# Dependency tracking of the expert-output scatters into the DRAM row buffer in `experts`

A Trainium2 kernel in Tile, reviewed for correctness before it was run.

## The reference

~~~python
import numpy as np
import jax
import jax.numpy as jnp
def _softmax(x, axis=-1):
    return jax.nn.softmax(x, axis=axis)
def _gelu(x):
    return jax.nn.gelu(x, approximate=True)
def _silu(x):
    return jax.nn.silu(x)
def _sigmoid(x):
    return jax.nn.sigmoid(x)
def _layernorm(x, axis=-1, eps=1e-05):
    m = jnp.mean(x, axis=axis, keepdims=True)
    v = jnp.var(x, axis=axis, keepdims=True)
    return (x - m) / jnp.sqrt(v + eps)
def _scatter_add(tgt, idx, src, axis=0):
    return tgt.at[idx].add(src)
def _segment_sum(src, seg, n):
    return jax.ops.segment_sum(src, seg, n)
kernel_name = 'mk_macaron_d1_jaxref_r8_0ca6c4'
def setup_inputs(seed: int=0):
    np.random.seed(seed)
    _w = jnp.asarray
    def _L0_attn_setup():
        import jax, jax.numpy as jnp
        import numpy as np
        B, S, H = (8, 512, 128)
        WIN = 128
        TOPK = max(1, int(WIN * 0.25))
        EPS = 1e-05
        NEG_SLOPE = 0.01
        key = jax.random.key(seed)
        ks = jax.random.split(key, 8)
        w_scale = 1.0 / np.sqrt(H)
        return {'x': jax.random.normal(ks[0], (B, S, H), jnp.float32), 'Wq': jax.random.uniform(ks[1], (H, H), jnp.float32, -w_scale, w_scale), 'bq': jax.random.uniform(ks[2], (H,), jnp.float32, -w_scale, w_scale), 'Wk': jax.random.uniform(ks[3], (H, H), jnp.float32, -w_scale, w_scale), 'bk': jax.random.uniform(ks[4], (H,), jnp.float32, -w_scale, w_scale), 'Wv': jax.random.uniform(ks[5], (H, H), jnp.float32, -w_scale, w_scale), 'bv': jax.random.uniform(ks[6], (H,), jnp.float32, -w_scale, w_scale), 'gamma': jnp.ones((H,), jnp.float32), 'beta': jnp.zeros((H,), jnp.float32)}
    _L0_attn_in = _L0_attn_setup()
    def _L0_ffn_setup():
        import jax, jax.numpy as jnp
        import numpy as np
        LN_EPS = 1e-05
        def _swiglu(h, w_gate_up, w_down):
            gu = h @ w_gate_up.T
            gate, up = jnp.split(gu, 2, axis=-1)
            return jax.nn.silu(gate) * up @ w_down.T
        key = jax.random.key(seed)
        ks = jax.random.split(key, 6)
        d_model, d_ff, E = (128, 512, 8)
        shared_d_ff = d_ff // 4
        routed_d_ff = d_ff - shared_d_ff
        B, S = (4, 256)
        x = jax.random.normal(ks[0], (B, S, d_model), dtype=jnp.float32)
        ln_gamma = jnp.ones((d_model,), jnp.float32)
        ln_beta = jnp.zeros((d_model,), jnp.float32)
        router_w = jax.random.normal(ks[1], (E, d_model), jnp.float32) * 0.02
        gate_up_w = jax.random.normal(ks[2], (E, 2 * routed_d_ff, d_model), jnp.float32) * (1.0 / np.sqrt(d_model))
        down_w = jax.random.normal(ks[3], (E, d_model, routed_d_ff), jnp.float32) * (1.0 / np.sqrt(routed_d_ff))
        shared_gate_up_w = jax.random.normal(ks[4], (2 * shared_d_ff, d_model), jnp.float32) * (1.0 / np.sqrt(d_model))
        shared_down_w = jax.random.normal(ks[5], (d_model, shared_d_ff), jnp.float32) * (1.0 / np.sqrt(shared_d_ff))
        return dict(x=x, ln_gamma=ln_gamma, ln_beta=ln_beta, router_w=router_w, gate_up_w=gate_up_w, down_w=down_w, shared_gate_up_w=shared_gate_up_w, shared_down_w=shared_down_w)
    _L0_ffn_in = _L0_ffn_setup()
    _d = {'L0_attn_x': _L0_attn_in['x'], 'L0_attn_Wq': _L0_attn_in['Wq'], 'L0_attn_bq': _L0_attn_in['bq'], 'L0_attn_Wk': _L0_attn_in['Wk'], 'L0_attn_bk': _L0_attn_in['bk'], 'L0_attn_Wv': _L0_attn_in['Wv'], 'L0_attn_bv': _L0_attn_in['bv'], 'L0_attn_gamma': _L0_attn_in['gamma'], 'L0_attn_beta': _L0_attn_in['beta'], 'L0_ffn_ln_gamma': _L0_ffn_in['ln_gamma'], 'L0_ffn_ln_beta': _L0_ffn_in['ln_beta'], 'L0_ffn_router_w': _L0_ffn_in['router_w'], 'L0_ffn_gate_up_w': _L0_ffn_in['gate_up_w'], 'L0_ffn_down_w': _L0_ffn_in['down_w'], 'L0_ffn_shared_gate_up_w': _L0_ffn_in['shared_gate_up_w'], 'L0_ffn_shared_down_w': _L0_ffn_in['shared_down_w']}
    _x0 = _d['L0_attn_x']
    _d['L0_attn_x'] = jax.random.normal(jax.random.fold_in(jax.random.key(seed), 1), (8, 512, 128), dtype=_x0.dtype)
    del _x0
    return _d
def reference(L0_attn_x, L0_attn_Wq, L0_attn_bq, L0_attn_Wk, L0_attn_bk, L0_attn_Wv, L0_attn_bv, L0_attn_gamma, L0_attn_beta, L0_ffn_ln_gamma, L0_ffn_ln_beta, L0_ffn_router_w, L0_ffn_gate_up_w, L0_ffn_down_w, L0_ffn_shared_gate_up_w, L0_ffn_shared_down_w):
    def _L0_attn_ref(x, Wq, bq, Wk, bk, Wv, bv, gamma, beta):
        import jax, jax.numpy as jnp
        import numpy as np
        B, S, H = (8, 512, 128)
        WIN = 128
        TOPK = max(1, int(WIN * 0.25))
        EPS = 1e-05
        NEG_SLOPE = 0.01
        b, s, h = x.shape
        nw = s // WIN
        xw = x.reshape(b, nw, WIN, h)
        q = jnp.einsum('bnwh,oh->bnwo', xw, Wq) + bq
        k = jnp.einsum('bnwh,oh->bnwo', xw, Wk) + bk
        v = jnp.einsum('bnwh,oh->bnwo', xw, Wv) + bv
        scores = jnp.einsum('bnqh,bnkh->bnqk', q, k) / np.float32(np.sqrt(H))
        _, top_idx = jax.lax.top_k(scores, TOPK)
        mask = jnp.put_along_axis(jnp.zeros(scores.shape, bool), top_idx, True, axis=-1, inplace=False)
        masked = jnp.where(mask, scores, -jnp.inf)
        masked = masked - jnp.max(masked, axis=-1, keepdims=True)
        attn = jax.nn.softmax(masked, axis=-1)
        out = jnp.einsum('bnqk,bnkh->bnqh', attn, v).reshape(b, s, h)
        out = jnp.where(out >= 0, out, NEG_SLOPE * out)
        r = out + x
        mu = jnp.mean(r, axis=-1, keepdims=True)
        var = jnp.var(r, axis=-1, keepdims=True)
        return (r - mu) / jnp.sqrt(var + EPS) * gamma + beta
    def _L0_ffn_ref(x, ln_gamma, ln_beta, router_w, gate_up_w, down_w, shared_gate_up_w, shared_down_w):
        import jax, jax.numpy as jnp
        import numpy as np
        LN_EPS = 1e-05
        def _swiglu(h, w_gate_up, w_down):
            gu = h @ w_gate_up.T
            gate, up = jnp.split(gu, 2, axis=-1)
            return jax.nn.silu(gate) * up @ w_down.T
        B, S, D = x.shape
        E = router_w.shape[0]
        top_k = 2
        xt = x.reshape(-1, D)
        mu = jnp.mean(xt, axis=-1, keepdims=True)
        var = jnp.mean(jnp.square(xt - mu), axis=-1, keepdims=True)
        normed = (xt - mu) * jax.lax.rsqrt(var + LN_EPS) * ln_gamma + ln_beta
        logits = normed.astype(jnp.float32) @ router_w.T
        probs = jax.nn.softmax(logits, axis=-1)
        top_v, top_i = jax.lax.top_k(probs, top_k)
        gates = jax.nn.softmax(top_v, axis=-1)
        comb = jnp.sum(jax.nn.one_hot(top_i, E, dtype=gates.dtype) * gates[..., None], axis=1)
        out = jnp.zeros_like(normed)
        for e in range(E):
            y = _swiglu(normed, gate_up_w[e], down_w[e])
            out = out + comb[:, e, None] * y
        out = out + _swiglu(normed, shared_gate_up_w, shared_down_w)
        return out.reshape(B, S, D)
    x = L0_attn_x
    x = x + 0.5 * _L0_ffn_ref(_layernorm(x, axis=-1), L0_ffn_ln_gamma, L0_ffn_ln_beta, L0_ffn_router_w, L0_ffn_gate_up_w, L0_ffn_down_w, L0_ffn_shared_gate_up_w, L0_ffn_shared_down_w)
    x = x + _L0_attn_ref(_layernorm(x, axis=-1), L0_attn_Wq, L0_attn_bq, L0_attn_Wk, L0_attn_bk, L0_attn_Wv, L0_attn_bv, L0_attn_gamma, L0_attn_beta)
    x = x + 0.5 * _L0_ffn_ref(_layernorm(x, axis=-1), L0_ffn_ln_gamma, L0_ffn_ln_beta, L0_ffn_router_w, L0_ffn_gate_up_w, L0_ffn_down_w, L0_ffn_shared_gate_up_w, L0_ffn_shared_down_w)
    return x
_drawn_inputs = setup_inputs
def setup_inputs(seed=0):
    import zlib
    import numpy as np
    out = dict(_drawn_inputs(seed))
    spreads = {'L0_attn_gamma': (1.0, 0.2),
     'L0_attn_beta': (0.0, 0.1),
     'L0_ffn_ln_gamma': (1.0, 0.2),
     'L0_ffn_ln_beta': (0.0, 0.1)}
    factors = {'L0_attn_bq': 4.704, 'L0_attn_bk': 8.0}
    for name, (base, spread) in spreads.items():
        noise = np.random.default_rng([zlib.crc32(name.encode()), seed]).standard_normal(out[name].shape)
        drawn = base * np.exp(spread * noise) if base else spread * noise
        out[name] = jnp.asarray(drawn.astype(out[name].dtype))
    for name, factor in factors.items():
        out[name] = (out[name] * factor).astype(out[name].dtype)
    return out
~~~

## The kernel before

This version passed the check below.

~~~python
from contextlib import ExitStack
import concourse.bass as bass
import concourse.tile as tile
from concourse import mybir
from concourse.masks import make_identity
from concourse._compat import with_exitstack
F32 = mybir.dt.float32
F16 = mybir.dt.float16
U32 = mybir.dt.uint32
I32 = mybir.dt.int32
AF = mybir.ActivationFunctionType
ALU = mybir.AluOpType
AX = mybir.AxisListType
P = 128
H = 128
NB = 8
W = 4
NE = 8
NF = 3
FF = NF * P
EW = 3 * FF
TOPK = 32
EPS = 1e-5
NEG_SLOPE = 0.01
TINY = 2.0**-126
TAKEN = -3.0e38
NG = 2
GB = NB // NG
GW = GB * W
GT = GW * P
NT = 2 * GT // P + NE - 1
NTP = (NT + 3) // 4 * 4
CH = 4
LAG = 0
EACH = 3
LEAD = 0
@with_exitstack
def kernel_body(
    ctx: ExitStack,
    tc: tile.TileContext,
    x: bass.AP,
    wqkvT: bass.AP,
    bqk: bass.AP,
    bv: bass.AP,
    attn_gamma: bass.AP,
    attn_beta: bass.AP,
    ffn_gb: bass.AP,
    router_wT: bass.AP,
    expert_w: bass.AP,
    sh_gate_upT: bass.AP,
    sh_downT: bass.AP,
    out: bass.AP,
):
    nc = tc.nc
    x_t = x.rearrange("b (w p) h -> b p w h", p=P)
    out_t = out.rearrange("b (w p) h -> b p w h", p=P)
    const = ctx.enter_context(tc.tile_pool(name="const", bufs=1))
    wts = ctx.enter_context(tc.tile_pool(name="wts", bufs=1))
    xpool = ctx.enter_context(tc.tile_pool(name="xpool", bufs=NB))
    grp = ctx.enter_context(tc.tile_pool(name="grp", bufs=2))
    one = ctx.enter_context(tc.tile_pool(name="one", bufs=1))
    front = ctx.enter_context(tc.tile_pool(name="front", bufs=GB))
    attn = ctx.enter_context(tc.tile_pool(name="attn", bufs=GB))
    work = ctx.enter_context(tc.tile_pool(name="work", bufs=2))
    small = ctx.enter_context(tc.tile_pool(name="small", bufs=2 * GB))
    hid = ctx.enter_context(tc.tile_pool(name="hid", bufs=3))
    gat = ctx.enter_context(tc.tile_pool(name="gat", bufs=4))
    ps_gu = ctx.enter_context(tc.tile_pool(name="ps_gu", bufs=3, space=bass.MemoryType.PSUM))
    ps_t = ctx.enter_context(tc.tile_pool(name="ps_t", bufs=1, space=bass.MemoryType.PSUM))
    ps_y = ctx.enter_context(tc.tile_pool(name="ps_y", bufs=1, space=bass.MemoryType.PSUM))
    ps_m = ctx.enter_context(tc.tile_pool(name="ps_m", bufs=3, space=bass.MemoryType.PSUM))
    dram = ctx.enter_context(tc.tile_pool(name="dram", bufs=1, space=bass.MemoryType.DRAM))
    xs = [xpool.tile([P, W, H], F32, tag="x", name=f"x_{b}") for b in range(NB)]
    for b in range(GB):
        nc.sync.dma_start(xs[b], x_t[b])
    gb = const.tile([P, 2], F32, tag="gb", name="gb")
    nc.sync.dma_start(gb, ffn_gb)
    rwT = const.tile([P, NE], F32, tag="rwT", name="rwT")
    nc.sync.dma_start(rwT, router_wT)
    gus = wts.tile([P, 2, P], F32, tag="gus", name="gu_sh")
    nc.sync.dma_start(gus, sh_gate_upT.rearrange("h (c f) -> h c f", f=P))
    dns = wts.tile([P, H], F32, tag="dns", name="dn_sh")
    nc.sync.dma_start(dns, sh_downT)
    for b in range(GB, NB):
        nc.sync.dma_start(xs[b], x_t[b])
    ew = wts.tile([P, NE * EW], F32, tag="ew", name="ew")
    for e in range(NE):
        nc.sync.dma_start(ew[:, e * EW : (e + 1) * EW], expert_w[e])
    wqkv = const.tile([P, 3, H], F32, tag="wqkv", name="wqkv")
    nc.sync.dma_start(wqkv, wqkvT.rearrange("t h o -> h t o"))
    bqk_sb = const.tile([P, 2], F32, tag="bqk", name="bqk_sb")
    nc.sync.dma_start(bqk_sb, bqk)
    bv_sb = const.tile([P, 1, H], F32, tag="bv", name="bv_sb")
    nc.sync.dma_start(bv_sb[:, 0, :], bv.to_broadcast([P, H]))
    ga_sb = const.tile([P, 1, H], F32, tag="ga", name="ga_sb")
    nc.sync.dma_start(ga_sb[:, 0, :], attn_gamma.to_broadcast([P, H]))
    be_sb = const.tile([P, 1, H], F32, tag="be", name="be_sb")
    nc.sync.dma_start(be_sb[:, 0, :], attn_beta.to_broadcast([P, H]))
    ident = const.tile([P, P], F32, tag="ident", name="ident")
    make_identity(nc, ident)
    mhalf = const.tile([P, GW], F32, tag="mhalf", name="mhalf")
    nc.gpsimd.memset(mhalf, -0.5)
    ones = const.tile([P, P], F32, tag="ones", name="ones")
    nc.gpsimd.memset(ones, 1.0)
    before = const.tile([P, P], F32, tag="before", name="before")
    nc.gpsimd.memset(before, 1.0)
    nc.gpsimd.affine_select(
        before, before, [[1, P]], ALU.is_gt, 0.0, base=0, channel_multiplier=-1
    )
    tri = const.tile([P, NE, NE], F32, tag="tri", name="tri")
    nc.gpsimd.memset(tri, 1.0)
    nc.gpsimd.affine_select(
        tri, tri, [[1, NE], [-1, NE]], ALU.is_ge, 0.0, base=0, channel_multiplier=0
    )
    zero = const.tile([1, H], F32, tag="zero", name="zero")
    nc.gpsimd.memset(zero, 0.0)
    def iota(name, shape, pattern, base=0, channel_multiplier=0, dtype=F32):
        t = const.tile(shape, dtype, tag=name, name=name)
        nc.gpsimd.iota(
            t, pattern, base=base, channel_multiplier=channel_multiplier,
            allow_small_or_imprecise_dtypes=True,
        )
        return t
    rev8 = iota("rev8", [P, 1, NE], [[0, 1], [-1, NE]], base=NE)
    lane = iota("lane", [P, 1, P], [[0, 1], [1, P]])
    tno = iota("tno", [P, 1, NTP], [[0, 1], [1, NTP]])
    fills = iota("fills", [P, 1, GW], [[0, 1], [P, GW]])
    toks = const.tile([P, 2, GW, 1], F16, tag="toks", name="toks")
    for k in range(2):
        sign = 1 - 2 * k
        nc.gpsimd.iota(
            toks[:, k], [[sign * P, GW], [0, 1]], base=sign, channel_multiplier=sign,
            allow_small_or_imprecise_dtypes=True,
        )
    PAD = GW // 2
    csum = []
    for i in range(2):
        t = const.tile([P, PAD + GW, NE], F32, tag=f"cs{i}", name=f"csum_{i}")
        nc.gpsimd.memset(t[:, 0:PAD, :], 0.0)
        csum.append(t)
    def stats(src, name):
        st = small.tile([P, W, 6], F32, tag="st", name=f"st{name}")
        mv = small.tile([P, W, 2], F32, tag="mv", name=f"mv{name}")
        for w in range(W):
            nc.vector.bn_stats(st[:, w, :], src[:, w, :])
        for w in range(W):
            nc.vector.bn_aggr(mv[:, w, :], st[:, w, :])
        return mv
    def scales(mv, name, factor=1.0, eps=EPS):
        ve = small.tile([P, W], F32, tag="ve", name=f"ve{name}")
        nc.gpsimd.tensor_scalar(ve, mv[:, :, 1], factor, eps, ALU.mult, ALU.add)
        rstd = small.tile([P, W], F32, tag="rstd", name=f"rstd{name}")
        nc.gpsimd.tensor_tensor(rstd, ve, mhalf[:, 0:W], ALU.pow)
        return rstd
    def shifts(mv, rstd, name):
        nb = small.tile([P, W], F32, tag="nb", name=f"nb{name}")
        nc.vector.scalar_tensor_tensor(nb, mv[:, :, 0], -1.0, rstd, ALU.mult, ALU.mult)
        return nb
    def normalize(dst, src, mv, rstd):
        for w in range(W):
            nc.vector.tensor_scalar(
                dst[:, w, :], src[:, w, :], mv[:, w, 0:1], rstd[:, w : w + 1],
                ALU.subtract, ALU.mult,
            )
    def normalize_act(dst, src, rstd, nb):
        for w in range(W):
            nc.scalar.activation(
                dst[:, w, :], src[:, w, :], AF.Identity,
                bias=nb[:, w : w + 1], scale=rstd[:, w : w + 1],
            )
    def transposed(src, name, n=W):
        tp = ps_m.tile([P, W, P], F32, tag="m", name=name)
        for w in range(n):
            nc.tensor.transpose(tp[:, w, :], src[:, w, :], ident)
        return tp
    routed = {}
    class Routing:
        pass
    def begin(key, g):
        r = routed[key, g] = Routing()
        r.rows = dram.tile([1 + GT, H], F32, tag=f"n{key}{g}", name=f"rows_{key}_{g}")
        r.ys = dram.tile([1 + 2 * GT, H], F32, tag=f"y{key}{g}", name=f"ys_{key}_{g}")
        nc.sync.dma_start(r.rows[0:1, :], zero)
        r.lgs = grp.tile([P, GW, NE], F32, tag="lgs", name=f"lgs_{key}_{g}")
        r.nT = {}
    def norm(key, b, on_act):
        g, i = divmod(b, GB)
        r = routed[key, g]
        xb = xs[b]
        nm = f"_{key}_{b}"
        mv = stats(xb, nm)
        yield
        rstd = scales(mv, nm, 1.0 + EPS, EPS * EPS)
        n = front.tile([P, W, H], F32, tag="n1", name=f"n1_{key}_{b}")
        if on_act:
            normalize_act(n, xb, rstd, shifts(mv, rstd, nm))
        else:
            normalize(n, xb, mv, rstd)
        rows_t = r.rows[1 : 1 + GT, :].rearrange("(b w p) h -> b p w h", p=P, w=W)
        nc.sync.dma_start(rows_t[i], n)
        yield
        tp = transposed(n, f"nTp_{key}_{b}")
        nT = r.nT[b] = front.tile([P, W, P], F32, tag="nT", name=f"nT_{key}_{b}")
        nc.scalar.activation(nT, tp, AF.Identity, bias=gb[:, 1:2], scale=gb[:, 0:1])
        yield
        lg = ps_m.tile([P, W, P], F32, tag="m", name=f"lg_{key}_{b}")
        for w in range(W):
            nc.tensor.matmul(lg[:, w, 0:NE], nT[:, w, :], rwT, start=True, stop=True)
        nc.vector.tensor_copy(r.lgs[:, i * W : (i + 1) * W, :], lg[:, :, 0:NE])
        yield
    def shared(key, b):
        g = b // GB
        xb, nT = xs[b], routed[key, g].nT[b]
        pg = ps_gu.tile([P, W, P], F32, tag="gu", name=f"pgs_{key}_{b}")
        nc.tensor.matmul(pg, gus[:, 0, :], nT, start=True, stop=True)
        pu = ps_gu.tile([P, W, P], F32, tag="gu", name=f"pus_{key}_{b}")
        nc.tensor.matmul(pu, gus[:, 1, :], nT, start=True, stop=True)
        s = work.tile([P, W, P], F32, tag="ss", name=f"ss_{key}_{b}")
        nc.scalar.activation(s, pg, AF.Silu)
        nc.vector.tensor_tensor(s, pu, s, ALU.mult)
        yield
        ysh = ps_m.tile([P, W, H], F32, tag="m", name=f"ysh_{key}_{b}")
        for w in range(W):
            nc.tensor.matmul(ysh[:, w, :], s[:, w, :], dns, start=True, stop=True)
        nc.vector.tensor_tensor(xb, ysh, xb, ALU.add)
        yield
    def route(key, g):
        r = routed[key, g]
        lgs = r.lgs
        full = [P, GW, NE]
        def big(tag):
            return one.tile(full, F32, tag=tag, name=f"{tag}_{key}_{g}")
        def col(tag):
            return one.tile([P, GW, 1], F32, tag=tag, name=f"{tag}_{key}_{g}")
        mx, sm, m0, m1, i0 = (col(t) for t in ("mx", "sm", "m0", "m1", "i0"))
        pr, eq, o0, o1 = (big(t) for t in ("pr", "eq", "o0", "o1"))
        nc.vector.tensor_reduce(mx[:, :, 0], lgs, AX.X, ALU.max)
        nc.vector.tensor_tensor(pr, lgs, mx.to_broadcast(full), ALU.subtract)
        nc.scalar.activation(pr, pr, AF.Exp)
        nc.vector.tensor_reduce(sm[:, :, 0], pr, AX.X, ALU.add)
        nc.vector.reciprocal(sm, sm)
        nc.vector.tensor_tensor(pr, pr, sm.to_broadcast(full), ALU.mult)
        nc.vector.scalar_tensor_tensor(pr, pr, TINY, pr, ALU.is_ge, ALU.mult)
        yield
        def first(o, m):
            nc.vector.tensor_reduce(m[:, :, 0], pr, AX.X, ALU.max)
            nc.vector.tensor_tensor(eq, pr, m.to_broadcast(full), ALU.is_equal)
            nc.vector.tensor_tensor(eq, eq, rev8.to_broadcast(full), ALU.mult)
            nc.vector.tensor_reduce(i0[:, :, 0], eq, AX.X, ALU.max)
            nc.vector.tensor_tensor(
                o, rev8.to_broadcast(full), i0.to_broadcast(full), ALU.is_equal
            )
        first(o0, m0)
        nc.vector.scalar_tensor_tensor(pr, o0, -4.0, pr, ALU.mult, ALU.add)
        yield
        first(o1, m1)
        yield
        a, c = csum
        own = big("own")
        nc.vector.tensor_tensor(own, o0, o1, ALU.add)
        nc.vector.tensor_copy(a[:, PAD:, :], own)
        step = 1
        while step < GW:
            nc.vector.tensor_tensor(
                c[:, PAD:, :], a[:, PAD:, :], a[:, PAD - step : PAD + GW - step, :], ALU.add
            )
            a, c = c, a
            step *= 2
        rank = ps_m.tile([P, W, P], F32, tag="m", name=f"rank_{key}_{g}")
        rank = rank.rearrange("p a b -> p (a b)")[:, 0 : (GW + 1) * NE]
        rank = rank.rearrange("p (w e) -> p w e", e=NE)
        nc.tensor.matmul(rank, ones, a[:, PAD - 1 :, :], start=True, stop=False)
        nc.tensor.matmul(rank[:, 0:GW, :], before, own, start=False, stop=True)
        yield
        cmp = one.tile([P, NE, GW], F32, tag="cmp", name=f"cmp_{key}_{g}")
        cnt = one.tile([P, NE, 1], F32, tag="cnt", name=f"cnt_{key}_{g}")
        nc.vector.tensor_copy(cnt[:, :, 0], rank[:, GW, :])
        nc.vector.tensor_tensor(
            cmp, cnt.to_broadcast([P, NE, GW]), fills.to_broadcast([P, NE, GW]), ALU.is_gt
        )
        tiles = one.tile([P, 1, NE], F32, tag="tiles", name=f"tiles_{key}_{g}")
        nc.vector.tensor_reduce(tiles[:, 0, :], cmp, AX.X, ALU.add)
        upto = one.tile([P, NE, NE], F32, tag="upto", name=f"upto_{key}_{g}")
        nc.vector.tensor_tensor(upto, tri, tiles.to_broadcast([P, NE, NE]), ALU.mult)
        end = one.tile([P, 1, NE], F32, tag="end", name=f"end_{key}_{g}")
        nc.vector.tensor_reduce(end[:, 0, :], upto, AX.X, ALU.add)
        base = one.tile([P, 1, NE], F32, tag="base", name=f"base_{key}_{g}")
        nc.vector.tensor_tensor(base, end, tiles, ALU.subtract)
        nc.vector.tensor_scalar(base, base, float(P), None, ALU.mult)
        yield
        at = big("at")
        nc.vector.tensor_tensor(at, rank[:, 0:GW, :], base.to_broadcast(full), ALU.add)
        posf = one.tile([P, 2, GW], F32, tag="posf", name=f"posf_{key}_{g}")
        for k, o in ((0, o0), (1, o1)):
            nc.vector.tensor_tensor(eq, o, at, ALU.mult)
            nc.vector.tensor_reduce(posf[:, k, :], eq, AX.X, ALU.add)
        pos = one.tile([P, 2 * GW, 1], U32, tag="pos", name=f"pos_{key}_{g}")
        nc.vector.tensor_copy(pos[:, :, 0], posf.rearrange("p k w -> p (k w)"))
        lo = one.tile([P, 2 * GW, 1], U32, tag="lo", name=f"lo_{key}_{g}")
        nc.vector.tensor_scalar(lo, pos, P - 1, None, ALU.bitwise_and)
        hi = one.tile([P, 2 * GW, 1], U32, tag="hi", name=f"hi_{key}_{g}")
        nc.vector.tensor_scalar(hi, pos, 7, None, ALU.logical_shift_right)
        yield
        hot = one.tile([P, 2 * GW, NTP], F16, tag="hot", name=f"hot_{key}_{g}")
        nc.vector.tensor_tensor(
            hot, tno.to_broadcast([P, 2 * GW, NTP]), hi.to_broadcast([P, 2 * GW, NTP]),
            ALU.is_equal,
        )
        for k in range(2):
            h = hot[:, k * GW : (k + 1) * GW, :]
            nc.vector.tensor_tensor(h, h, toks[:, k].to_broadcast([P, GW, NTP]), ALU.mult)
        yield
        inv = ps_m.tile([P, W, P], F32, tag="m", name=f"inv_{key}_{g}")
        inv = inv.rearrange("p a b -> p (a b)")[:, 0:NTP]
        part = 8
        for q in range(0, 2 * GW, part):
            lanes = work.tile([P, part, P], F16, tag="lanes", name=f"lanes_{key}_{g}_{q}")
            nc.vector.tensor_tensor(
                lanes, lane.to_broadcast([P, part, P]),
                lo[:, q : q + part, :].to_broadcast([P, part, P]), ALU.is_equal,
            )
            for j in range(part):
                i = q + j
                nc.tensor.matmul(
                    inv, lanes[:, j, :], hot[:, i, :], start=(i == 0), stop=(i == 2 * GW - 1)
                )
            yield
        r.src = grp.tile([P, NTP], U32, tag="src", name=f"src_{key}_{g}")
        signed = one.tile([P, NTP], F32, tag="signed", name=f"signed_{key}_{g}")
        nc.vector.tensor_copy(signed, inv)
        nc.vector.scalar_tensor_tensor(r.src, signed, -1.0, signed, ALU.mult, ALU.max)
        whose = one.tile([P, NTP, NE], F32, tag="whose", name=f"whose_{key}_{g}")
        nc.vector.tensor_tensor(
            whose, end.to_broadcast([P, NTP, NE]),
            tno.rearrange("p o t -> p t o").to_broadcast([P, NTP, NE]), ALU.is_le,
        )
        ex = one.tile([P, NTP], F32, tag="ex", name=f"ex_{key}_{g}")
        nc.vector.tensor_reduce(ex, whose, AX.X, ALU.add)
        r.off = grp.tile([P, NTP], I32, tag="off", name=f"off_{key}_{g}")
        nc.vector.tensor_scalar(r.off, ex, float(NE - 1), float(EW), ALU.min, ALU.mult)
        second = one.tile([P, NTP], F32, tag="second", name=f"second_{key}_{g}")
        nc.vector.tensor_scalar(second, signed, 0.0, float(GT), ALU.is_lt, ALU.mult)
        r.dst = grp.tile([P, NTP], U32, tag="dst", name=f"dst_{key}_{g}")
        nc.vector.tensor_tensor(r.dst, r.src, second, ALU.add)
        th = col("th")
        nc.vector.tensor_tensor(th, m0, m1, ALU.subtract)
        nc.scalar.activation(th, th, AF.Tanh, scale=0.5)
        r.gates = grp.tile([P, 2, GW], F32, tag="gates", name=f"gates_{key}_{g}")
        nc.vector.tensor_scalar(r.gates[:, 0, :], th[:, :, 0], 0.25, 0.25, ALU.mult, ALU.add)
        nc.vector.tensor_scalar(r.gates[:, 1, :], th[:, :, 0], -0.25, 0.25, ALU.mult, ALU.add)
        yield
    def experts(key, g):
        r = routed[key, g]
        r.written = []
        got, offs, hs, ys = {}, {}, {}, {}
        def fetch(c):
            n = min(CH, NT - c * CH)
            xg = gat.tile([P, CH, H], F32, tag="xg", name=f"xg_{key}_{g}_{c}")
            for j in range(n):
                t = c * CH + j
                nc.gpsimd.indirect_dma_start(
                    xg[:, j, :], None, r.rows,
                    bass.IndirectOffsetOnAxis(ap=r.src[:, t : t + 1], axis=0),
                )
            got[c] = xg, n
        def turn(c):
            xg, n = got[c]
            tp = transposed(xg, f"xTp_{key}_{g}_{c}", n)
            xT = gat.tile([P, CH, P], F32, tag="xT", name=f"xT_{key}_{g}_{c}")
            nc.scalar.activation(
                xT[:, 0:n, :], tp[:, 0:n, :], AF.Identity, bias=gb[:, 1:2], scale=gb[:, 0:1]
            )
            _, vals = nc.values_load_multi_w_load_instructions(
                r.off[0:1, c * CH : c * CH + CH], engines=[mybir.EngineType.PE],
                min_val=0, max_val=(NE - 1) * EW,
                skip_runtime_bounds_check_because="clamped to the last expert's offset",
            )
            for j in range(n):
                offs[c * CH + j] = vals[j]
            got[c] = xT, n
        def up(t):
            xT = got[t // CH][0][:, t % CH, :]
            o = offs[t]
            pg = ps_gu.tile([P, FF], F32, tag="gu", name=f"pg_{key}_{g}_{t}")
            nc.tensor.matmul(pg, xT, ew[:, bass.ds(o, FF)], start=True, stop=True)
            pu = ps_gu.tile([P, FF], F32, tag="gu", name=f"pu_{key}_{g}_{t}")
            nc.tensor.matmul(pu, xT, ew[:, bass.ds(o + FF, FF)], start=True, stop=True)
            s = hid.tile([P, NF, P], F32, tag="s", name=f"s_{key}_{g}_{t}")
            sf = s.rearrange("p f t -> p (f t)")
            nc.scalar.activation(sf, pg, AF.Silu)
            nc.vector.tensor_tensor(sf, pu, sf, ALU.mult)
            hs[t] = s
        def flip(t):
            s = hs[t]
            tp = ps_t.tile([P, NF, P], F32, tag="t", name=f"hTp_{key}_{g}_{t}")
            for f in range(NF):
                nc.tensor.transpose(tp[:, f, :], s[:, f, :], ident)
            hT = hid.tile([P, NF, P], F32, tag="hT", name=f"hT_{key}_{g}_{t}")
            nc.scalar.copy(hT, tp)
            hs[t] = hT
        def down(t):
            hT, o = hs.pop(t), offs[t]
            c, j = divmod(t, CH)
            if j == 0:
                ys[c] = ps_y.tile([P, CH, H], F32, tag="y", name=f"y_{key}_{g}_{c}")
            y = ys[c]
            for f in range(NF):
                nc.tensor.matmul(
                    y[:, j, :], hT[:, f, :], ew[:, bass.ds(o + 2 * FF + f * H, H)],
                    start=(f == 0), stop=(f == NF - 1),
                )
            if j == CH - 1 or t == NT - 1:
                yb = gat.tile([P, CH, H], F32, tag="yb", name=f"yb_{key}_{g}_{c}")
                nc.scalar.copy(yb[:, 0 : j + 1, :], y[:, 0 : j + 1, :])
                for i in range(j + 1):
                    u = c * CH + i
                    put = nc.gpsimd.indirect_dma_start(
                        r.ys, bass.IndirectOffsetOnAxis(ap=r.dst[:, u : u + 1], axis=0),
                        yb[:, i, :], None,
                    )
                    r.written.append(put)
        chunks = (NT + CH - 1) // CH
        ahead = 3
        for c in range(min(ahead, chunks)):
            fetch(c)
        for t in range(NT + 2):
            if t < NT:
                if t % CH == 0:
                    c = t // CH
                    turn(c)
                    if c + ahead < chunks:
                        fetch(c + ahead)
                up(t)
            if 0 <= t - 1 < NT:
                flip(t - 1)
            if 0 <= t - 2 < NT:
                down(t - 2)
            yield
    def combine(key, b):
        g, i = divmod(b, GB)
        r = routed[key, g]
        xb = xs[b]
        yg = gat.tile([P, 2, W, H], F32, tag="yg", name=f"yg_{key}_{b}")
        ys_t = r.ys[1 : 1 + 2 * GT, :].rearrange("(k b w p) h -> b k p w h", k=2, p=P, w=W)
        for k in range(2):
            nc.sync.dma_start(yg[:, k], ys_t[i, k])
        yield
        for w in range(W):
            for k in range(2):
                q = i * W + w
                nc.vector.scalar_tensor_tensor(
                    xb[:, w, :], yg[:, k, w, :], r.gates[:, k, q : q + 1], xb[:, w, :],
                    ALU.mult, ALU.add,
                )
        yield
    def attention(b):
        xb = xs[b]
        h = attn.tile([P, W, H], F32, tag="h", name=f"ha_{b}")
        mv = stats(xb, f"_a_{b}")
        yield
        rstd = scales(mv, f"_a_{b}")
        normalize_act(h, xb, rstd, shifts(mv, rstd, f"_a_{b}"))
        nc.gpsimd.tensor_tensor(xb, xb, be_sb.to_broadcast([P, W, H]), ALU.add)
        yield
        tp = transposed(h, f"hTp_{b}")
        hT = attn.tile([P, W, P], F32, tag="a0", name=f"haT_{b}")
        nc.scalar.copy(hT, tp)
        yield
        qkT = []
        for i, s in enumerate("qk"):
            pq = ps_m.tile([P, W, P], F32, tag="m", name=f"p{s}_{b}")
            nc.tensor.matmul(pq, wqkv[:, i, :], hT, start=True, stop=True)
            t = attn.tile([P, W, P], F32, tag=f"a{i + 1}", name=f"{s}T_{b}")
            nc.scalar.activation(t, pq, AF.Identity, bias=bqk_sb[:, i : i + 1])
            qkT.append(t)
        yield
        psc = ps_m.tile([P, W, P], F32, tag="m", name=f"psc_{b}")
        for w in range(W):
            nc.tensor.matmul(psc[:, w, :], qkT[0][:, w, :], qkT[1][:, w, :], start=True, stop=True)
        sc = attn.tile([P, W, P], F32, tag="sc", name=f"sc_{b}")
        nc.scalar.activation(sc, psc, AF.Copy, scale=float(H) ** -0.5)
        yield
        pv = ps_m.tile([P, W, H], F32, tag="m", name=f"pv_{b}")
        for w in range(W):
            nc.tensor.matmul(pv[:, w, :], hT[:, w, :], wqkv[:, 2, :], start=True, stop=True)
        v = attn.tile([P, W, H], F32, tag="v", name=f"v_{b}")
        nc.vector.tensor_tensor(v, pv, bv_sb.to_broadcast([P, W, H]), ALU.add)
        yield
        tk = attn.tile([P, W, P], F32, tag="a0", name=f"tk_{b}")
        src = sc
        for r in range(TOPK // 8):
            m8 = small.tile([P, W, 8], F32, tag="am8", name=f"am8_{b}_{r}")
            for w in range(W):
                nc.vector.max(m8[:, w, :], src[:, w, :])
            if r == 0:
                nm = small.tile([P, W], F32, tag="nm", name=f"nm_{b}")
                nc.vector.tensor_scalar(nm, m8[:, :, 0], -1.0, None, ALU.mult)
            yield
            for w in range(W):
                nc.vector.match_replace(tk[:, w, :], m8[:, w, :], src[:, w, :], TAKEN)
            if r == 0:
                for w in range(W):
                    nc.scalar.activation(
                        sc[:, w, :], sc[:, w, :], AF.Exp, bias=nm[:, w : w + 1]
                    )
            src = tk
            yield
        nc.vector.scalar_tensor_tensor(sc, tk, TAKEN, sc, ALU.is_equal, ALU.mult)
        rs = small.tile([P, W, 1], F32, tag="rs", name=f"rs_{b}")
        nc.vector.tensor_reduce(rs[:, :, 0], sc, AX.X, ALU.add)
        nc.vector.reciprocal(rs, rs)
        yield
        tp = transposed(sc, f"pTp_{b}")
        pT = attn.tile([P, W, P], F32, tag="a1", name=f"pT_{b}")
        nc.scalar.copy(pT, tp)
        yield
        po = ps_m.tile([P, W, H], F32, tag="m", name=f"po_{b}")
        for w in range(W):
            nc.tensor.matmul(po[:, w, :], pT[:, w, :], v[:, w, :], start=True, stop=True)
        o = attn.tile([P, W, H], F32, tag="a2", name=f"o_{b}")
        for w in range(W):
            nc.scalar.activation(
                o[:, w, :], po[:, w, :], AF.Copy, scale=rs[:, w, :]
            )
        nc.vector.scalar_tensor_tensor(o, o, NEG_SLOPE, o, ALU.mult, ALU.max)
        nc.gpsimd.tensor_tensor(o, o, h, ALU.add)
        yield
        mv = stats(o, f"_o_{b}")
        yield
        rstd = scales(mv, f"_o_{b}")
        normalize_act(o, o, rstd, shifts(mv, rstd, f"_o_{b}"))
        nc.gpsimd.tensor_tensor(o, o, ga_sb.to_broadcast([P, W, H]), ALU.mult)
        nc.vector.tensor_tensor(xb, xb, o, ALU.add)
        yield
    def chain(*gens):
        for g in gens:
            yield from g
    def together(gens, lag=0):
        gens, n = list(gens), 0
        live = dict(enumerate(gens))
        while live:
            for i in list(live):
                if n >= i * lag:
                    try:
                        next(live[i])
                    except StopIteration:
                        del live[i]
                        continue
                    yield
            n += 1
    def side(main, beside, each, lead=0):
        for _ in range(lead):
            next(beside, None)
        for _ in main:
            for _ in range(each):
                next(beside, None)
        for _ in beside:
            pass
    def blocks(g):
        return range(g * GB, (g + 1) * GB)
    def run(gen):
        for _ in gen:
            pass
    def per_block(b):
        return chain(combine(0, b), attention(b), norm(1, b, True), shared(1, b))
    def between(g):
        begin(1, g)
        return chain(together((per_block(b) for b in blocks(g)), LAG), route(1, g))
    def finish(g):
        for b in blocks(g):
            yield from combine(1, b)
            nc.sync.dma_start(out_t[b], xs[b])
    for g in range(NG):
        begin(0, g)
    run(together(norm(0, b, False) for b in blocks(0)))
    run(route(0, 0))
    nc.gpsimd.tensor_scalar(dns, dns, 0.5, None, ALU.mult)
    run(together(shared(0, b) for b in blocks(0)))
    run(together((chain(norm(0, b, False), shared(0, b)) for b in blocks(1)), 1))
    side(experts(0, 0), route(0, 1), 1)
    side(experts(0, 1), between(0), EACH, LEAD)
    side(experts(1, 0), between(1), EACH, LEAD)
    side(experts(1, 1), finish(0), 1)
    run(finish(1))
def kernel(**inputs):
    import numpy as np
    import concourse.bacc as bacc
    from concourse.bass_utils import run_bass_kernel_spmd
    a = {k: np.asarray(v) for k, v in inputs.items()}
    down = a["L0_ffn_down_w"].transpose(0, 2, 1).reshape(NE, NF, P, H).transpose(0, 2, 1, 3)
    arrays = {
        "x": a["L0_attn_x"],
        "wqkvT": np.stack([a["L0_attn_Wq"].T, a["L0_attn_Wk"].T, a["L0_attn_Wv"].T]),
        "bqk": np.stack([a["L0_attn_bq"], a["L0_attn_bk"]], axis=1),
        "bv": a["L0_attn_bv"][None],
        "attn_gamma": a["L0_attn_gamma"][None],
        "attn_beta": a["L0_attn_beta"][None],
        "ffn_gb": np.stack([a["L0_ffn_ln_gamma"], a["L0_ffn_ln_beta"]], axis=1),
        "router_wT": a["L0_ffn_router_w"].T,
        "expert_w": np.concatenate(
            [a["L0_ffn_gate_up_w"].transpose(0, 2, 1), down.reshape(NE, P, NF * H)], axis=2
        ),
        "sh_gate_upT": a["L0_ffn_shared_gate_up_w"].T,
        "sh_downT": a["L0_ffn_shared_down_w"].T,
    }
    arrays = {f"in_{k}": np.ascontiguousarray(v) for k, v in arrays.items()}
    nc = bacc.Bacc("TRN2", target_bir_lowering=False, num_devices=1)
    args = [
        nc.dram_tensor(k, v.shape, mybir.dt.from_np(v.dtype), kind="ExternalInput").ap()
        for k, v in arrays.items()
    ]
    out = nc.dram_tensor("out_x", a["L0_attn_x"].shape, F32, kind="ExternalOutput").ap()
    with tile.TileContext(nc) as tc:
        kernel_body(tc, *args, out)
    r = run_bass_kernel_spmd(nc, [arrays], core_ids=[0])
    return r.results[0]["out_x"]
~~~

## The change

The expert loop scatters each finished tile of 128 rows into `r.ys` by indirect DMA, and every scatter names the whole of `r.ys` as its destination. The scheduler therefore makes each scatter wait for the one before it. The change puts all scatters of one routing group into a no-dependency group, on the ground that each tile writes the rows of other tokens, so that their completion latencies overlap. Reads in `combine` are left out of the group and should still wait for the scatters.

~~~diff
--- before.py
+++ after.py
@@ -350,9 +350,9 @@
         nc.vector.tensor_scalar(r.gates[:, 1, :], th[:, :, 0], -0.25, 0.25, ALU.mult, ALU.add)
         yield
     def experts(key, g):
         r = routed[key, g]
-        r.written = []
+        r.written, r.group = [], f"ys_{key}_{g}"
         got, offs, hs, ys = {}, {}, {}, {}
         def fetch(c):
             n = min(CH, NT - c * CH)
             xg = gat.tile([P, CH, H], F32, tag="xg", name=f"xg_{key}_{g}_{c}")
@@ -417,8 +417,11 @@
                     put = nc.gpsimd.indirect_dma_start(
                         r.ys, bass.IndirectOffsetOnAxis(ap=r.dst[:, u : u + 1], axis=0),
                         yb[:, i, :], None,
                     )
+                    put = put.ins
+                    tc.declare_no_dep(put, group=r.group, reason="rows of other tokens")
+                    tc.add_to_no_dep_group(r.group, put)
                     r.written.append(put)
         chunks = (NT + CH - 1) // CH
         ahead = 3
         for c in range(min(ahead, chunks)):
~~~

## The check

The check is the build for the chip, then a run in the instruction-level simulator with its race detector on. The run must end, and the outputs must be finite and agree with the reference within bounds. The ways it can end:

A. it passes
B. a data race: two accesses to the same memory (SBUF, PSUM or DRAM) that nothing orders, a PSUM bank conflict among them
C. a semaphore race: a wait that different increments can meet, or an increment or clear that is not ordered with a wait and can change what the wait sees
D. deadlock or hang: instructions wait on each other for ever, whether the build finds the cycle, the simulator stops, or the run times out
E. NaN or inf turns up in an output or on the way
F. wrong values: finite, but they differ from the reference by more than the check allows
G. a read of memory that was never written or still holds another tile's data, or an access out of bounds
H. the build refuses the kernel: no space, an operand or instruction that the hardware rules do not allow, or a check of the builder such as low-precision accumulation
I. the chip stops the program with an error

## The review, before the run

**What the change removes.** Each `put` writes `r.ys` through `r.dst[:, u : u + 1]`. The tracker sees 39 writes to one whole tensor and orders them in a chain. After `tc.declare_no_dep(put, group=r.group, ...)` and `tc.add_to_no_dep_group(r.group, put)`, no put waits for another. The values must then show that the row sets are disjoint.

**Are they disjoint?** For real tokens, yes. `toks` holds ±(1 + p + 128w). First choices go to rows 1..2048, and second choices go to the same rows plus `GT` = 2048. Each (token, choice) pair has one slot, so rows 1..4096 are each written once.

For padding, no. NT = 2·2048/128 + 7 = 39 tiles, which is 4992 slots for 4096 entries, so 896 slots are always empty. In an empty slot `inv` is 0 and `signed` is 0. Then `r.src` is 0, `second` is `0 < 0` times GT, which is 0, and `r.dst` is 0. Every empty slot writes row 0 of `r.ys`. A tile holds at most 128 empty slots, so at least seven of the 39 puts write row 0 for any routing. The reason string "rows of other tokens" is untrue for them.

**Does anything else order those puts?** The puts of a chunk are issued back to back in `for i in range(j + 1)`, from different slices of one `yb`, with no compute between them. `yb` has four slots, so reuse orders puts only four chunks apart. With about 64 empty slots in each expert's last tile, about three whole tiles at the tail are empty. Those are tiles 36, 37 and 38, all in the last chunk, and each sends 128 rows to row 0. The issuing queue does not help: the Trainium skill's DMA page says that two DMAs through the same engine and queue are not ordered in their writes, and that only the completion semaphore is. The removed dependency was that wait.

**Consequence for values.** `combine` reads `r.ys[1 : 1 + 2 * GT, :]`, so row 0 is never read and the numbers would survive. A race detector that follows the rows actually written would still report two unordered writes. One that takes the whole tensor would report any two puts.

**Readers.** The loads in `combine` are outside the group and should keep a dependency on the puts. If the tracker keeps only the latest covering writer, a load would wait for put 38 alone, and puts 0–37 are no longer ordered before it by the chain. `r.written` is filled but never used to add such edges. This is a second route to the same class of fault.

**Checked and found safe**
- The group holds only puts, so the waits of a put on `yb` and `r.dst` remain.
- The slot release of `yb` depends on all its accessors, including all four puts.
- Group names `ys_{key}_{g}` match the four separate DRAM tiles; no group spans two tensors.
- The gathers from `r.rows` also read row 0 many times, but they only read.
- Duplicate row-0 writes inside one DMA were there before, and that version passed.
- PSUM tiles, matmul flags, shapes and dtypes are untouched; `ps_y` reuse does not involve the puts.
- No wait is added, so no new cycle can form. More scatters in flight load the Pool queue, but it already carried up to twelve unchained gathers.

**Least trusted place:** the no-dependency declaration on `put`, given that padding maps to `r.dst` = 0. What remains open is whether the detector honours the declaration or treats one queue as ordered; either would let it pass.

Chances: A 0.32, B 0.57, C 0.02, D 0.01, E 0.01, F 0.02, G 0.02, H 0.02, I 0.01.

Forecast: B

## The result

The version failed with a data race.

~~~text
RaceCondition: Single-core race (core 0)
WRITE(ys_0_0_178) without proper synchronization with prior op WRITE(ys_0_0_178) that updates DMASW2_49 to 144, but this WRITE only waited on DMASW2_49 >= 128. Both are SDMA packets (numbered per (queue, engine) ring, over the whole run, in the order their producers registered them): prior is packets on SWDGE queue 0 (qPoolDynamic) engines 0,1,2,3,4,5,6,7,8,9,10,11,12,13,14,15 (#66 on engine 0); current is packets on SWDGE queue 0 (qPoolDynamic) engines 11,12,13,14,15 (#73 on engine 0): the two DMAs spray these bytes over their engines differently (or the simulator does not know which engine m [cut]
Prior Instruction I-1542 :  PL DMACopy wait:S[DMASW2_49]>=128 out=[dt.float32@ys_0_0_178_set:[[128, 4097], [1, 128]]] in=[dt.float32@yb_0_0_5_1529_set+384:[[512, 128], [1, 128]], dt.uint32@dst_0_0_437_set+23:[[40, 128], [1, 1]], R[Pool_last_index_1540]] queue=qPoolDynamic mode=Copy oob_is_err=True cce_op=AluOpType.bypass single_packet=False ant_dge_precooked=False  update:S[DMASW2_49]+=16
Current Instruction I-1634 :  PL DMACopy wait:S[DMASW1_49]>=144 out=[dt.float32@ys_0_0_178_set:[[128, 4097], [1, 128]]] in=[dt.float32@yb_0_0_6_1624_set+256:[[512, 128], [1, 128]], dt.uint32@dst_0_0_437_set+26:[[40, 128], [1, 1]], R[Pool_last_index_1632]] queue=qPoolDynamic mode=Copy oob_is_err=True cce_op=AluOpType.bypass single_packet=False ant_dge_precooked=False  update:S[DMASW1_49]+=16
~~~

## The repair

A later version passed the same check. Against the failing version:

~~~diff
--- before.py
+++ after.py
@@ -132,6 +132,7 @@
             toks[:, k], [[sign * P, GW], [0, 1]], base=sign, channel_multiplier=sign,
             allow_small_or_imprecise_dtypes=True,
         )
+    spare = iota("spare", [P, NTP], [[P, NTP]], base=1 + 2 * GT, channel_multiplier=1)
     PAD = GW // 2
     csum = []
     for i in range(2):
@@ -179,7 +180,7 @@
     def begin(key, g):
         r = routed[key, g] = Routing()
         r.rows = dram.tile([1 + GT, H], F32, tag=f"n{key}{g}", name=f"rows_{key}_{g}")
-        r.ys = dram.tile([1 + 2 * GT, H], F32, tag=f"y{key}{g}", name=f"ys_{key}_{g}")
+        r.ys = dram.tile([1 + 2 * GT + NTP * P, H], F32, tag=f"y{key}{g}", name=f"ys_{key}_{g}")
         nc.sync.dma_start(r.rows[0:1, :], zero)
         r.lgs = grp.tile([P, GW, NE], F32, tag="lgs", name=f"lgs_{key}_{g}")
         r.nT = {}
@@ -341,7 +342,10 @@
         second = one.tile([P, NTP], F32, tag="second", name=f"second_{key}_{g}")
         nc.vector.tensor_scalar(second, signed, 0.0, float(GT), ALU.is_lt, ALU.mult)
         r.dst = grp.tile([P, NTP], U32, tag="dst", name=f"dst_{key}_{g}")
-        nc.vector.tensor_tensor(r.dst, r.src, second, ALU.add)
+        nc.vector.tensor_tensor(second, second, r.src, ALU.add)
+        nobody = one.tile([P, NTP], F32, tag="nobody", name=f"nobody_{key}_{g}")
+        nc.vector.scalar_tensor_tensor(nobody, signed, 0.0, spare, ALU.is_equal, ALU.mult)
+        nc.vector.tensor_tensor(r.dst, second, nobody, ALU.add)
         th = col("th")
         nc.vector.tensor_tensor(th, m0, m1, ALU.subtract)
         nc.scalar.activation(th, th, AF.Tanh, scale=0.5)
~~~

## Which parts matter

Each of these was run through the same check:

- only the part of the repair at lines 135 to 135 (from `PAD = GW // 2`) of the failing version: failed with a data race, as before
- only the part of the repair at lines 182 to 182 (from `r.ys = dram.tile([1 + 2 * GT, H], F32, tag=f"y{key}{g}", name=f"ys_{ke`) of the failing version: failed with a data race, as before
- the repair without its part at lines 344 to 344 (from `nc.vector.tensor_tensor(r.dst, r.src, second, ALU.add)`) of the failing version: failed with a data race, as before

## Why

**The fault.** The two added lines `tc.declare_no_dep(put, group=r.group, ...)` and `tc.add_to_no_dep_group(r.group, put)` remove the dependencies among all scatters of one group. Their reason, `"rows of other tokens"`, does not hold for empty slots.

A group has NT = 39 tiles, or 4992 slots, for 4096 (token, choice) entries, so 896 slots are empty. In an empty slot `signed` is 0, so `r.src` is 0 and `second` is 0. The line `nc.vector.tensor_tensor(r.dst, r.src, second, ALU.add)` then gives row 0. Real entries have distinct rows from 1 to 4096, so row 0 is the only row two scatters can share.

**Reading the message.** A put's source is `yb[:, i, :]`, 128 elements per `i`, and its index column is `u = c * CH + i`.
- The prior reads `yb_0_0_5` at +384 and `dst` column 23, so c = 5, i = 3, u = 23.
- The current reads `yb_0_0_6` at +256 and column 26, so c = 6, i = 2, u = 26.

Both `out=` patterns name the whole tensor, yet the message lists only engines 11 to 15 for the current. Empty slots are the last lanes of an expert's last tile, which fits. The detector therefore appears to follow the rows actually written.

The prior raises DMASW2_49 to 144. The message credits the current with no more than 128 on that semaphore, and the one printed wait of 128 on it stands on the prior. The current's own printed wait is DMASW1_49 >= 144, on the semaphore that it updates itself. No wait shown makes it wait for put 23 to complete.

**Why this pair (inference).** Each printed DMA waits for the previous DMA on its own semaphore. With eight software-DMA semaphores used in rotation, a DMA is ordered behind the one eight places earlier, and the in-order issue carries that to everything older. Going from DMASW2 to DMASW1 is seven steps, and #66 to #73 is also seven. The pair lies just inside the unordered window. Puts from chunk 0 onward also had no mutual dependency, but pairs inside the window need a common row to race. The routing counts that make tiles 23 and 26 both partly empty are not printed.

**The repair.** `spare` holds 4097 + 128·t + p for column t and partition p. `nobody` is `spare` where `signed` equals 0 and zero elsewhere. The last add leaves real entries unchanged and sends each empty slot to a row of its own.

With NTP = 40 the largest row is 4097 + 128·39 + 127 = 9216. The enlarged `r.ys` has 1 + 4096 + 5120 = 9217 rows, so the index fits, and the value is exact in fp32. `combine` still reads rows 1 to 4096.

This is a cure, not a silencing: the no-dependency lines stay, and the row sets are now disjoint, as they claim.

**What the parts show.** The `spare` table alone still races, and so does the larger `r.ys` alone. The repair without the new `r.dst` lines also still races. The lines that change `r.dst` are therefore necessary. They need `spare` to exist, and they need the larger tensor to stay in bounds; the message prints `oob_is_err=True`. New `r.dst` with the old `r.ys` size was not run.

The `put.ins` line, the group name and the order of the `combine` loads are not at fault, since the repair leaves them unchanged and passes. Taking out the no-dependency lines leads back to the earlier version, which passed, at the cost of the chain.

**Not settled.** The message is cut. Why the prior lists all 16 engines, and which other DMAs lie between the two puts, is not shown.

## On a chip

The unordered writes would be real: the Trainium skill's page "DMA: Bandwidth & Descriptors" says two DMAs through one engine and queue are not ordered in their writes. By the code the harm would stop there, because `combine` reads only `r.ys[1 : 1 + 2 * GT, :]` and row 0 is never read; no chip run is shown.

## The review in hindsight

The review was right. The deciding step was to test the declared reason against padding as well as real tokens: "In an empty slot `inv` is 0 and `signed` is 0", hence `r.dst` is 0. The count of 896 empty slots then forced at least seven puts onto row 0.

One flaw is real but did not change the letter. Under "Does anything else order those puts?" the review said "`yb` has four slots, so reuse orders puts only four chunks apart" and, apart from the issuing queue, weighed no other wait. The printed waits show each of the two scatters also waiting for the previous DMA on its own semaphore, which probably orders all but the nearest few. The review pointed at tiles 36 to 38, which this does not rule out, while the report names puts 23 and 26, more likely the partly empty last tiles of two experts.

It left open whether the detector follows rows or whole tensors. The partial engine list, and a repair that keeps the declaration and changes the rows written, point to rows. Its second route, loads in `combine` left unordered, is closed: the repaired version passed with that code untouched.

## What to carry to other kernels

When a change declares that writes need no mutual ordering because they touch different rows, compute the index for every slot, padding and sentinel values included. A shared dump row that nothing reads keeps the numbers right but still makes two unordered writes. Give each padded slot its own destination inside an enlarged buffer, or keep the dependency; being on one DMA queue does not order two writes.
